# A change to a kernel

A Trainium2 kernel in raw Bass for eight cores. Each change is traced through the code before it is run; then its result is given, and at the end why.

## The inputs

From the reference program:

~~~python
kernel_name = 'mk_macaron_d1_jaxref_1024_ad44dd'
def setup_inputs(seed: int = 0):
    np.random.seed(seed)
    _w = jnp.asarray
    def _L0_attn_setup():
        import jax, jax.numpy as jnp
        import numpy as np
        EMBED_DIM = 1024
        NUM_HEADS = 16
        D_K = EMBED_DIM // NUM_HEADS
        MAX_LEN = 1024
        BATCH = 4
        SEQ = 1024
        key = jax.random.key(seed)
        ks = jax.random.split(key, 6)
        s = 1.0 / np.sqrt(EMBED_DIM)
        return {'x': jax.random.normal(ks[0], (BATCH, SEQ, EMBED_DIM), jnp.float32), 'Wq': jax.random.normal(ks[1], (EMBED_DIM, EMBED_DIM), jnp.float32) * s, 'bq': jnp.zeros((EMBED_DIM,), jnp.float32), 'Wk': jax.random.normal(ks[2], (EMBED_DIM, EMBED_DIM), jnp.float32) * s, 'bk': jnp.zeros((EMBED_DIM,), jnp.float32), 'Wv': jax.random.normal(ks[3], (EMBED_DIM, EMBED_DIM), jnp.float32) * s, 'bv': jnp.zeros((EMBED_DIM,), jnp.float32), 'Wo': jax.random.normal(ks[4], (EMBED_DIM, EMBED_DIM), jnp.float32) * s, 'bo': jnp.zeros((EMBED_DIM,), jnp.float32), 'rel_table': jax.random.normal(ks[5], (2 * MAX_LEN - 1, D_K), jnp.float32)}
    _L0_attn_in = _L0_attn_setup()
    def _L0_ffn_setup():
        import jax, jax.numpy as jnp
        import numpy as np
        DM = 1024
        NEXPERTS = 32
        EXPERTSETS = 4
        EXPERTSIZE = 32
        BATCH, SEQ = (4, 2048)
        key = jax.random.key(seed)
        k0, k1, k2, k3 = jax.random.split(key, 4)
        scale = 0.02
        x = jax.random.normal(k0, (BATCH, SEQ, DM), jnp.float32)
        controller = jax.random.normal(k1, (DM, NEXPERTS, EXPERTSETS), jnp.float32) * scale
        f1 = jax.random.normal(k2, (DM, NEXPERTS, EXPERTSETS, EXPERTSIZE), jnp.float32) * scale
        bias = jnp.zeros((NEXPERTS, EXPERTSETS, EXPERTSIZE), jnp.float32)
        f2 = jax.random.normal(k3, (NEXPERTS, EXPERTSETS, EXPERTSIZE, DM), jnp.float32) * scale
        return {'x': x, 'controller': controller, 'f1': f1, 'bias': bias, 'f2': f2}
    _L0_ffn_in = _L0_ffn_setup()
    _d = {
        "L0_attn_x": _L0_attn_in["x"],
        "L0_attn_Wq": _L0_attn_in["Wq"],
        "L0_attn_bq": _L0_attn_in["bq"],
        "L0_attn_Wk": _L0_attn_in["Wk"],
        "L0_attn_bk": _L0_attn_in["bk"],
        "L0_attn_Wv": _L0_attn_in["Wv"],
        "L0_attn_bv": _L0_attn_in["bv"],
        "L0_attn_Wo": _L0_attn_in["Wo"],
        "L0_attn_bo": _L0_attn_in["bo"],
        "L0_attn_rel_table": _L0_attn_in["rel_table"],
        "L0_ffn_controller": _L0_ffn_in["controller"],
        "L0_ffn_f1": _L0_ffn_in["f1"],
        "L0_ffn_bias": _L0_ffn_in["bias"],
        "L0_ffn_f2": _L0_ffn_in["f2"],
    }
    _x0 = _d["L0_attn_x"]
    _d["L0_attn_x"] = jax.random.normal(jax.random.fold_in(jax.random.key(seed), 1), (8, 2048, 1024), dtype=_x0.dtype)
    del _x0
    return _d
~~~

## The kernel

This version passes the check below. Parts that the changes do not touch are left out, as marked.

~~~python
import numpy as np
from contextlib import ExitStack
import concourse.bass as bass
import concourse.mybir as mybir
from concourse.bass_utils import run_bass_kernel_spmd
from concourse.ap import AP
F32 = mybir.dt.float32
AF = mybir.ActivationFunctionType
ALU = mybir.AluOpType
AX = mybir.AxisListType
S = 2048
DM = 1024
NPAIR = 8
NT = 16
NES = 128
TG = 32
FF = 32
# ... lines 18 to 44 stand in the diff
XNT = 2304
WB = XNT + 8192
QB = WB + 6144
GB = QB + 12288
SB0 = GB + 4096
XB = SB0 + 8192
YB = XB + 4096
OB = YB + 8192
BVA = OB + 1024
# ... lines 54 to 62 left out
LNB = RZB + 4
assert LNB + 4 * 16 <= SCRW
XLB = SB0
XNB = XB
NU = 16 * NPAIR
# ... lines 68 to 74 left out
def tbase(m):
    return NPAIR_TC * (m // 16) + sum(len(tchunks(k)) for k in range(m % 16))
# ... lines 77 to 87 left out
def rbase(n, hf):
    k = (n // 16) * sum(nred(q) for q in range(16)) + sum(nred(q) for q in range(n % 16))
    return k + (2 * len(segs(n % 16, 0)) if hf else 0)
def build_nc():
# ... lines 92 to 96 left out
    wot = nc.dram_tensor("wot", [DM, DM], F32, kind="ExternalInput").ap()
# ... lines 98 to 100 left out
    borep = nc.dram_tensor("borep", [128, DM], F32, kind="ExternalInput").ap()
    gttd = nc.dram_tensor("gttd", [128, 4095], F32, kind="ExternalInput").ap()
    ctrlc = nc.dram_tensor("ctrlc", [128, 1024], F32, kind="ExternalInput").ap()
    f1r = nc.dram_tensor("f1r", [DM, NES * FF], F32, kind="ExternalInput").ap()
# ... lines 105 to 110 left out
    xs1 = nc.dram_tensor("xs1", [S, DM], F32).ap()
    xs2 = nc.dram_tensor("xs2", [S, DM], F32).ap()
    aofm = nc.dram_tensor("aofm", [DM, S], F32).ap()
# ... lines 114 to 116 left out
    with ExitStack() as stack:
        SCR = stack.enter_context(nc.sbuf_tensor("SCR", [128, SCRW], F32))
        IDENT = stack.enter_context(nc.sbuf_tensor("IDENT", [128, 128], F32))
        TIE4 = stack.enter_context(nc.sbuf_tensor("TIE4", [128, 128], F32))
# ... lines 121 to 123 left out
        PS = stack.enter_context(nc.psum_tensor("PS", [128, 4096], F32))
        SB = SCR[:, :].tensor
        PSB = PS[:, :].tensor
        MKB = MASK[:, :].tensor
        def scr(lo, hi, p0=0, p1=128):
            return SCR[p0:p1, lo:hi]
        def sem(name):
            return stack.enter_context(nc.semaphore(name))
        def sems(name, n):
            return [sem(name + str(k)) for k in range(n)]
        ld, gm, cl = sem("ld"), sem("gm"), sem("cl")
        hx = sems("hx", 4)
        s_hbn, s_hmv, s_hln, s_hrd, s_h = sem("s_hbn"), sem("s_hmv"), sem("s_hln"), sem("s_hrd"), sem("s_h")
        s_hT, s_he, s_lg, s_ta, s_mx, s_pm, s_pT, s_pb = (
            sem("s_hT"), sem("s_he"), sem("s_lg"), sem("s_ta"), sem("s_mx"), sem("s_pm"), sem("s_pT"), sem("s_pb"))
        f1l, s_dp, s_da, s_dd, s_f1 = sems("f1l", 2), sem("s_dp"), sem("s_da"), sem("s_dd"), sem("s_f1")
# ... lines 140 to 148 stand in the diff
        s_xt, s_xe, xw, wl, xl = sem("s_xt"), sem("s_xe"), sems("xw", 4), sems("wl", 2), sems("xl", 2)
        s_nb, s_pq, s_qe, s_vp, s_ve = sem("s_nb"), sem("s_pq"), sem("s_qe"), sem("s_vp"), sem("s_ve")
        s_tb, s_te, gs, ps = sem("s_tb"), sem("s_te"), sems("gs", 4), sems("ps", 2)
        s_ct, s_mn, s_xp, s_tr = sem("s_ct"), sem("s_mn"), sem("s_xp"), sem("s_tr")
        ex, s_dg, s_pv, s_rc, s_rr = sems("ex", 2), sem("s_dg"), sem("s_pv"), sem("s_rc"), sem("s_rr")
        s_rz, s_oc, s_om, ow = sem("s_rz"), sem("s_oc"), sem("s_om"), sems("ow", 2)
# ... lines 155 to 175 stand in the diff
            for j in range(32):
                for b, done in ((0, s_ia), (1, s_id)):
# ... lines 178 to 184 stand in the diff
            for k in range(8):
                e.wait_ge(iw[k], 16 * 8 * (l + 1))
            for t in range(4):
                sp_inter(e, l, t)
            for t in range(NT):
                if t + 4 < NT:
                    e.wait_ge(s_cb, 16 * l + t + 1)
# ... lines 192 to 203 stand in the diff
                e.dma_start(out=AP(SB, WB + 3072 * (p % 2) + 1024 * n, [[SCRW, 128], [128, 8], [1, 128]]),
                            in_=AP(wt.tensor, 128 * p, [[DM, 128], [128 * DM, 8], [1, 128]])).then_inc(wl[p % 2], 16)
        def sp_chunk(e, ci):
            e.dma_start(out=AP(SB, XNT + 4096 * (ci % 2), [[SCRW, 128], [512, 8], [1, 512]]),
                        in_=AP(xnt.tensor, 512 * (ci % 4), [[S, 128], [128 * S, 8], [1, 512]])).then_inc(xl[ci % 2], 16)
        def sp_pos(e, n):
            q = n % 16
            j0, j1 = jwin(q)
            gn = tbase(n + 1)
            for g in range(gn - len(tchunks(q)), gn):
                e.wait_ge(gs[g % 4], 16 * (g // 4 + 1))
            if n >= 2:
                e.wait_ge(s_tr, 2 * (n - 1))
            e.dma_start(out=AP(SB, SB0 + 4096 * (n % 2) + j0, [[SCRW, 128], [2048, 2], [1, j1 - j0]]),
                        in_=AP(gsl.tensor, (n % 3) * 256 * QW + 127,
                               [[QW - 1, 128], [128 * QW, 2], [1, j1 - j0]])).then_inc(ps[n % 2], 16)
        def sp_exchange(e, n):
            e.wait_ge(s_tr, 2 * (n + 1))
            if n >= 2:
                e.wait_ge(s_pv, n - 1)
            for d in (1, 3):
                for a in range(4):
                    c = (a + d) % 4
                    e.dma_start(out=AP(SB, SCRW * 32 * c + YB + 4096 * (n % 2) + 512 * a, [[SCRW, 32], [2048, 2], [1, 512]]),
                                in_=AP(SB, SCRW * 32 * a + XB + 512 * c,
                                       [[SCRW, 32], [2048, 2], [1, 512]])).then_inc(ex[n % 2], 16)
        def sp_attn(e):
            for k in range(4):
                e.wait_ge(so0[k], 64)
            for t in range(NT):
# ... lines 234 to 243 left out
                e.dma_start(out=scr(XLB + 1024 * (t % 4), XLB + 1024 * (t % 4) + 1024),
                            in_=xs1[128 * t:128 * (t + 1), :]).then_inc(lt[t % 4], 16)
            for c in range(4):
                e.wait_ge(s_xe, 4 * (c + 1))
                e.dma_start(out=AP(xnt.tensor, 512 * c, [[S, 128], [128 * S, 8], [1, 512]]),
                            in_=AP(SB, XNT + 4096 * (c % 2), [[SCRW, 128], [512, 8], [1, 512]])).then_inc(xw[c], 16)
            for c in range(4):
                e.wait_ge(xw[c], 16)
# ... lines 252 to 286 stand in the diff
                        in_=scr(OB + 512 * (k % 2), OB + 512 * (k % 2) + 512)).then_inc(ow[k % 2], 16)
        def pool_attn(e):
            for n in range(NU):
                e.wait_ge(s_tr, 2 * (n + 1))
                if n >= 2:
                    e.wait_ge(s_pv, n - 1)
                for d in (0, 2):
                    for a in range(4):
                        c = (a + d) % 4
                        i = e.tensor_copy(AP(SB, SCRW * 32 * c + YB + 4096 * (n % 2) + 512 * a,
                                             [[SCRW, 32], [2048, 2], [1, 512]]),
                                          AP(SB, SCRW * 32 * a + XB + 512 * c, [[SCRW, 32], [2048, 2], [1, 512]]))
# ... lines 299 to 327 stand in the diff
            if m == 0:
                e.wait_ge(s_pb, 16 * l + 2 * k + 2)
            if d >= 2:
                if d % 2 == 0:
                    e.wait_ge(s_da, 32 * l + d // 2)
                else:
                    e.wait_ge(s_dd, 32 * l + d // 2)
            for t in (2 * k, 2 * k + 1):
# ... lines 336 to 343 stand in the diff
            if k == 0:
                e.wait_ge(f1l[m % 2], 16 * (4 * l + m // 2 + 1))
                e.wait_ge(s_da, 32 * l + 4 * (m + 1))
# ... lines 347 to 355 stand in the diff
        def pe_f2(e, l, j):
            if j % 4 == 0:
                e.wait_ge(s_in, 8 * l + j // 4 + 1)
# ... lines 359 to 361 left out
            if j >= 2:
                e.wait_ge(s_ia, 32 * l + j - 1)
                e.wait_ge(s_id, 32 * l + j - 1)
# ... lines 365 to 372 stand in the diff
            e.wait_ge(il[t % 4], 16 * (4 * l + t // 4 + 1))
            if t == 0:
                e.wait_ge(s_ia, 32 * (l + 1))
                e.wait_ge(s_id, 32 * (l + 1))
            if t >= 4:
                e.wait_ge(s_res, 16 * l + t - 3)
# ... lines 379 to 396 stand in the diff
                        pe_dispatch(e, l, m, k)
                    if m >= 1:
                        pe_f1(e, l, m - 1, k)
            for j in range(32):
                pe_f2(e, l, j)
            for t in range(NT):
                pe_combine(e, l, t)
        def pe_content(e, n, hf):
            p, q = n // 16, n % 16
            for b in range(2):
                for h in range(2):
                    i = e.matmul(PS[:, 1024 * h + 512 * b:1024 * h + 512 * b + 512],
# ... lines 409 to 414 left out
        def pe_table(e, m, k):
            p, q = m // 16, m % 16
            o, wd = tchunks(q)[k][1]
            g = tbase(m) + k
# ... lines 419 to 421 left out
            for h in range(2):
                i = e.matmul(PS[:, 2048 + 512 * h:2048 + 512 * h + wd],
# ... lines 424 to 431 left out
        def pe_vblock(e, v):
            p, ci, b = v // 16, v // 4, v % 4
            for m in range(8):
                x0 = XNT + 4096 * (ci % 2) + 512 * m + 128 * b
                w0 = WB + 3072 * (p % 2) + 2048 + 128 * m
                i = e.matmul(PS[:, 3072:3200], scr(x0, x0 + 128), scr(w0, w0 + 128), start=(m == 0), stop=(m == 7))
            i.then_inc(s_vp, 1)
        def pe_qk(e, ci, w, m0, m1, out):
            p = ci // 4
            for m in range(m0, m1):
                w0 = WB + 3072 * (p % 2) + 1024 * w + 128 * m
                x0 = XNT + 4096 * (ci % 2) + 512 * m
# ... lines 444 to 460 left out
        def pe_attn(e):
# ... lines 462 to 487 left out
            for n in range(NU):
# ... lines 489 to 491 left out
                if n >= 1:
                    e.wait_ge(s_mn, rbase(n, 0))
# ... lines 494 to 498 left out
                if n >= 1 and v < 16 * NPAIR:
# ... lines 500 to 503 left out
                    if n >= 2:
                        e.wait_ge(s_om, n - 1)
                    pe_vblock(e, v)
                pe_table_at(e, n, 1)
                e.wait_ge(s_mn, rbase(n, 1))
                pe_content(e, n, 1)
                pe_table_at(e, n, 2)
                if proj:
# ... lines 512 to 517 left out
                    pe_qk(e, ci, s // 2, 4 * (s % 2), 4 * (s % 2) + 4, PS[:, 3584:4096])
                pe_table_at(e, n, 3)
                if n >= 1:
                    if v < 16 * NPAIR:
                        e.wait_ge(s_ve, v + 1)
                    elif n >= 2:
# ... lines 524 to 599 stand in the diff
                k = 2 * (j % 4) + 1
# ... lines 601 to 609 stand in the diff
                                       ALU.mult, ALU.add).then_inc(s_res, 1)
        def dve_scores(e, n, hf):
            q, r = n % 16, rbase(n, hf)
# ... lines 613 to 617 left out
            for k, (a, b, far) in enumerate(sg):
                for h in range(2):
                    st = SB0 + 4096 * (n % 2) + 2048 * h
                    mn = MNB + 4 * h + 8 * (n % 2)
                    acc = scr(mn + off + k, mn + off + k + 1)
                    if off + k:
                        e.wait_ge(s_mn, r + 2 * k + h - 1)
# ... lines 625 to 627 left out
                    pc = PS[:, 1024 * h + a - 1024 * hf:1024 * h + b - 1024 * hf]
                    if far:
                        fc = FCB + 2 * (n % 3) + h
                        e.tensor_scalar(scr(st + a, st + b), pc, scr(fc, fc + 1), init, ALU.add, ALU.min,
                                        accum_out=acc).then_inc(s_mn, 1)
                    else:
                        e.tensor_tensor_reduce(scr(st + a, st + b), pc, scr(st + a, st + b), 1.0, init,
                                               ALU.add, ALU.min, acc).then_inc(s_mn, 1)
        def dve_turn(e, n, h):
# ... lines 637 to 640 left out
            e.transpose(AP(SB, XB + 2048 * h, [[SCRW, 128], [512, 4], [32, 16], [1, 32]]),
                        AP(SB, SB0 + 4096 * (n % 2) + 2048 * h,
                           [[SCRW, 128], [32, 4], [128, 16], [1, 32]])).then_inc(s_tr, 1)
        def dve_recip(e, n):
            z = ZB + 2 * (n % 2)
            e.reciprocal(scr(RZB + 2 * (n % 2), RZB + 2 * (n % 2) + 2), scr(z, z + 2)).then_inc(s_rc, 1)
            e.wait_ge(s_rc, n + 1)
# ... lines 648 to 656 stand in the diff
        def dve_v(e, v):
            p = v // 16
            v0 = QB + 6144 * (p % 2) + 4096 + 128 * (v % 16)
            e.wait_ge(s_vp, v + 1)
            e.tensor_tensor(scr(v0, v0 + 128), PS[:, 3072:3200], scr(BVA + 128 * p, BVA + 128 * p + 128),
                            ALU.add).then_inc(s_ve, 1)
        def dve_norm(e, t):
            x0 = XLB + 1024 * (t % 4)
            st = LNB + 16 * (t % 4)
            e.wait_ge(lt[t % 4], 16 * (t // 4 + 1))
            for k in range(2):
                e.bn_stats(scr(st + 6 * k, st + 6 * k + 6), scr(x0 + 512 * k, x0 + 512 * k + 512)).then_inc(s_bn, 1)
            e.wait_ge(s_bn, 2 * t + 2)
            e.bn_aggr(scr(st + 12, st + 14), scr(st, st + 12)).then_inc(s_mv, 1)
        def dve_xn(e, t):
            x0 = XLB + 1024 * (t % 4)
            st = LNB + 16 * (t % 4)
            xb = XNB + 1024 * (t % 4)
# ... lines 675 to 677 left out
            e.tensor_scalar(scr(xb, xb + 1024), scr(x0, x0 + 1024), scr(st + 12, st + 13), scr(st + 15, st + 16),
                            ALU.subtract, ALU.mult).then_inc(s_xn, 1)
        def dve_attn(e):
            dve_norm(e, 0)
            for t in range(NT + 4):
                if t + 1 < NT:
                    dve_norm(e, t + 1)
                if t < NT:
# ... lines 686 to 692 left out
            for n in range(NU):
                dve_scores(e, n, 0)
                if n >= 1 and n + 15 < 16 * NPAIR:
                    dve_v(e, n + 15)
                dve_scores(e, n, 1)
                dve_turn(e, n, 0)
                dve_turn(e, n, 1)
# ... lines 700 to 760 stand in the diff
            g = tbase(m) + k
            o, wd = tchunks(q)[k][1]
            e.wait_ge(s_tb, g + 1)
            if (q < 7 and k == len(tchunks(q)) - 1) or (q > 8 and k == 0):
                c = wd - 1 if q < 7 else 0
                e.activation(scr(FCB + 2 * (m % 3), FCB + 2 * (m % 3) + 2),
                             AP(PSB, 2048 + c, [[4096, 128], [512, 2]]), AF.Copy, scale=1.0)
            if g >= 4:
                e.wait_ge(gs[g % 4], 16 * (g // 4))
            gb = GB + 1024 * (g % 4)
            e.activation(AP(SB, gb, [[SCRW, 128], [512, 2], [1, wd]]),
                         AP(PSB, 2048, [[4096, 128], [512, 2], [1, wd]]),
                         AF.Copy, scale=1.0).then_inc(s_te, 1)
        def act_store(e, m, k):
            q = m % 16
            g = tbase(m) + k
            o, wd = tchunks(q)[k][1]
            e.wait_ge(s_te, g + 1)
            e.dma_start(out=AP(gsl.tensor, (m % 3) * 256 * QW + o, [[QW, 128], [128 * QW, 2], [1, wd]]),
                        in_=AP(SB, GB + 1024 * (g % 4), [[SCRW, 128], [512, 2], [1, wd]])).then_inc(gs[g % 4], 16)
        def act_table_at(e, n, pos, store):
            if n + 2 < NU:
# ... lines 783 to 788 left out
        def act_exp(e, n, h):
            st = SB0 + 4096 * (n % 2) + 2048 * h
# ... lines 791 to 796 left out
        def act_qk(e, ci, w, src):
# ... lines 798 to 802 left out
            if w == 0:
                e.activation(scr(dst, dst + 512), src, AF.Identity, bias=scr(NBQ + p, NBQ + p + 1),
                             scale=-0.125).then_inc(s_qe, 1)
            else:
                e.activation(scr(dst, dst + 512), src, AF.Identity, bias=scr(BKA + p, BKA + p + 1),
                             scale=1.0).then_inc(s_qe, 1)
# ... lines 809 to 812 left out
        def act_rstd(e, t):
            st = LNB + 16 * (t % 4)
            e.wait_ge(s_mv, t + 1)
            e.activation(scr(st + 14, st + 15), scr(st + 13, st + 14), AF.Ln, bias=EPS[:, 0:1],
                         scale=1.0).then_inc(s_ln, 1)
            e.wait_ge(s_ln, t + 1)
            e.activation(scr(st + 15, st + 16), scr(st + 14, st + 15), AF.Exp, scale=-0.5).then_inc(s_rd, 1)
        def act_attn(e):
            for t in range(4):
                act_rstd(e, t)
            for t in range(NT):
                c, b = t // 4, t % 4
                e.wait_ge(s_xt, t + 1)
                if b == 0 and c >= 2:
                    e.wait_ge(s_vp, 4 * (c - 1))
                    e.wait_ge(xw[c - 2], 16)
                e.activation(AP(SB, XNT + 4096 * (c % 2) + 128 * b, [[SCRW, 128], [512, 8], [1, 128]]),
                             PS[:, 1024 * (t % 2):1024 * (t % 2) + 1024], AF.Copy, scale=1.0).then_inc(s_xe, 1)
                if b == 3:
# ... lines 832 to 834 left out
                    act_qk(e, c, 0, PS[:, 3584:4096])
                    act_qk(e, c, 1, PS[:, 2048:2560])
# ... lines 837 to 840 left out
            for n in range(NU):
# ... lines 842 to 851 left out
                if p + 1 < NPAIR and s % 2 == 1:
                    act_qk(e, ci, s // 2, PS[:, 3584:4096])
                act_table_at(e, n, 3, False)
                if n >= 1:
                    act_ocopy(e, n - 1)
# ... lines 857 to 868 stand in the diff
                e.dma_start(out=IDENT[:, :], in_=identh[:, :]).then_inc(ld, 16)
                e.dma_start(out=TIE4[:, :], in_=tie4h[:, :]).then_inc(ld, 16)
                e.dma_start(out=MASK[:, :], in_=maskh[:, :]).then_inc(ld, 16)
                e.dma_start(out=F1B[:, :], in_=f1bt[:, :]).then_inc(ld, 16)
                sp_ffn(e, 0, x, xs1, so0)
                sp_attn(e)
                sp_ffn(e, 1, xs2, out, so1)
                for k in range(4):
                    e.wait_ge(so1[k], 64)
# ... lines 878 to 894 left out
            def _(e):
                e.wait_ge(ld, 64)
                e.wait_ge(gm, 1)
                act_ffn(e, 0, x, so0)
# ... lines 899 to 937 left out
~~~

## The check

Each version is built for the chip and then run in the instruction-level simulator with its race detector on. The run must end, and the outputs must be finite and agree with the reference within bounds. A version can fail by a data race, a semaphore race, a deadlock, NaN or inf, wrong values, a read of memory that it has not written, or a refusal by the build. The simulator fills memory that was never written with NaN and refuses most reads of bytes that still belong to an earlier tile. The race detector takes semaphore waits and drains, with what follows from them, as order. Queue order serves between TensorE's matmuls and transposes, except in the row-tile case below; on another engine it does not order a compute instruction's write after an earlier compute instruction's read, whatever the distance. It also counts as data races, when nothing orders them, two engines on one PSUM bank and 32-partition quadrant, reads included; two matmuls from different row tiles of one tiling mode into one bank and quadrant; and two Pool instructions in which different Q7 cores both read or both write the same 16 partitions, the cores being counted from each operand's start partition. A wait on an engine's compute instruction covers its earlier compute instructions. Most reads of SBUF or PSUM bytes last written under another tensor's name are refused, padding included.

## Change 1, to the kernel above

~~~diff
--- before.py
+++ after.py
@@ -18,27 +18,28 @@
 NG = 64
 QW = 2175
 SCRW = 56256
-HB = 0
-DT = 16384
-FW = 32768
-PB = 40960
-PTB = 45056
-CT = 47104
-HLN = 48128
-MXB = 48192
-XR = DT
-HTB = DT + 4096
-LGB = DT + 6144
+HB = (0, 37120)
+DT = (16384, 0)
+FW = ((32768, 36864), (33024, 28928))
+PB = (40960, 22784)
+PTB = (45056, 26880)
+CT = (47104, 54528)
+HLN = (48128, 55552)
+MXB = (48192, 55616)
+XR = (16384, 28928)
+HTB = (20480, 0)
+LGB = (22528, 2048)
 F2W = HB
-INB = HB + 12288
+INB = (HB[0] + 12288, HB[1] + 12288)
 ITS = DT
 XC = PB
-INTER = (DT + 8192, DT + 12288, FW, FW + 4096)
-assert MXB + 16 <= SCRW
-AOF = 0
-WOB = 16384
-XTO = 24576
-BOR = 26624
+INTER = tuple((DT[k] + 8192, DT[k] + 12288, FW[k][0], FW[k][1]) for k in range(2))
+HTP = ((0, 1024), (2048, 2048))
+LGP = ((2048, 2560), (3072, 3072))
+PTP = ((3072, 3584), (3584, 3584))
+WOB = 2304
+AOF = tuple(10496 + 2048 * p for p in range(5)) + (33024, 35072, 20736)
+BOR = 53504
 RT = 0
 RT0 = 896
 RTW = 2303
@@ -140,9 +141,9 @@
         s_fe, s_in, f2l, s_f2, s_ia, s_id = sem("s_fe"), sem("s_in"), sems("f2l", 12), sem("s_f2"), sem("s_ia"), sem("s_id")
         iw, il, cx = sems("iw", 8), sems("il", 4), sems("cx", 4)
         s_cb, s_res = sem("s_cb"), sem("s_res")
-        so0, so1, sa = sems("so0", 4), sems("so1", 4), sems("sa", 2)
+        so0, so1, sa = sems("so0", 4), sems("so1", 4), sems("sa", 4)
         gt, rt, wo = sem("gt"), sem("rt"), sem("wo")
-        oa, xt = sem("oa"), sems("xt", 2)
+        oa, xt = sem("oa"), sems("xt", 4)
         s_op, s_o1, s_o2 = sem("s_op"), sem("s_o1"), sem("s_o2")
         lt, s_bn, s_mv, s_ln, s_rd, s_xn = (
             sems("lt", 4), sem("s_bn"), sem("s_mv"), sem("s_ln"), sem("s_rd"), sem("s_xn"))
@@ -155,21 +156,34 @@
         def f2_count(l, j):
             return l * len(range(j % 12, 32, 12)) + j // 12 + 1
         def sp_ffn(e, l, src, dst, so):
-            if l == 1:
-                for k in range(2):
-                    e.wait_ge(sa[k], 16 * 8)
-            for t in range(NT):
-                if t == 2:
-                    e.dma_start(out=scr(CT, CT + 1024), in_=ctrlc[:, :]).then_inc(cl, 16)
-                if t >= 4:
-                    e.wait_ge(s_h, 16 * l + t - 3)
-                e.dma_start(out=scr(XR + 1024 * (t % 4), XR + 1024 * (t % 4) + 1024),
-                            in_=src[128 * t:128 * (t + 1), :]).then_inc(hx[t % 4], 16)
-            for m in range(8):
+            if l == 0:
+                for t in range(NT):
+                    if t == 2:
+                        e.dma_start(out=scr(CT[l], CT[l] + 1024), in_=ctrlc[:, :]).then_inc(cl, 16)
+                    if t >= 4:
+                        e.wait_ge(s_h, t - 3)
+                    e.dma_start(out=scr(XR[l] + 1024 * (t % 4), XR[l] + 1024 * (t % 4) + 1024),
+                                in_=src[128 * t:128 * (t + 1), :]).then_inc(hx[t % 4], 16)
+                sp_f1(e, l, 0)
+            else:
+                for t in range(NT):
+                    if t >= 1 and t + 3 < NT:
+                        e.wait_ge(s_h, 16 * l + t)
+                        e.wait_ge(sa[(t - 1) % 4], 16 * ((t - 1) // 4 + 1))
+                        sp_residual(e, t + 3)
+                    if t == NT - 1:
+                        e.wait_ge(s_op, NT)
+                        sp_f1(e, l, 0)
+                    e.wait_ge(s_o2, t + 1)
+                    e.dma_start(out=xs2[128 * t:128 * (t + 1), :],
+                                in_=scr(XR[l] + 1024 * (t % 4), XR[l] + 1024 * (t % 4) + 1024)).then_inc(sa[t % 4], 16)
+                e.wait_ge(s_h, 16 * (l + 1))
+                for k in range(4):
+                    e.wait_ge(sa[k], 64)
+            for m in range(1, 8):
                 if m >= 2:
                     e.wait_ge(s_f1, 64 * l + 8 * (m - 1))
-                e.dma_start(out=scr(FW + 4096 * (m % 2), FW + 4096 * (m % 2) + 4096),
-                            in_=f1r[128 * m:128 * (m + 1), :]).then_inc(f1l[m % 2], 16)
+                sp_f1(e, l, m)
             e.wait_ge(s_dp, 64 * (l + 1))
             for j in range(12):
                 sp_f2(e, l, j)
@@ -178,7 +192,7 @@
                     e.wait_ge(done, 32 * l + j + 1)
                     k = 2 * (j % 4) + b
                     e.dma_start(out=itb[256 * j + 128 * b:256 * j + 128 * b + 128, :],
-                                in_=scr(ITS + 1024 * k, ITS + 1024 * k + 1024)).then_inc(iw[k], 16)
+                                in_=scr(ITS[l] + 1024 * k, ITS[l] + 1024 * k + 1024)).then_inc(iw[k], 16)
                 if j + 12 < 32:
                     e.wait_ge(s_f2, 32 * l + j + 1)
                     sp_f2(e, l, j + 12)
@@ -192,12 +206,18 @@
                     sp_inter(e, l, t + 4)
                 e.wait_ge(s_res, 16 * l + t + 1)
                 e.dma_start(out=dst[128 * t:128 * (t + 1), :],
-                            in_=scr(XC + 1024 * (t % 4), XC + 1024 * (t % 4) + 1024)).then_inc(so[t % 4], 16)
+                            in_=scr(XC[l] + 1024 * (t % 4), XC[l] + 1024 * (t % 4) + 1024)).then_inc(so[t % 4], 16)
+        def sp_f1(e, l, m):
+            e.dma_start(out=scr(FW[l][m % 2], FW[l][m % 2] + 4096),
+                        in_=f1r[128 * m:128 * (m + 1), :]).then_inc(f1l[m % 2], 16)
+        def sp_residual(e, t):
+            e.dma_start(out=scr(XR[1] + 1024 * (t % 4), XR[1] + 1024 * (t % 4) + 1024),
+                        in_=xs1[128 * t:128 * (t + 1), :]).then_inc(xt[t % 4], 16)
         def sp_f2(e, l, j):
-            e.dma_start(out=scr(F2W + 1024 * (j % 12), F2W + 1024 * (j % 12) + 1024),
+            e.dma_start(out=scr(F2W[l] + 1024 * (j % 12), F2W[l] + 1024 * (j % 12) + 1024),
                         in_=f2r[128 * j:128 * (j + 1), :]).then_inc(f2l[j % 12], 16)
         def sp_inter(e, l, t):
-            e.dma_start(out=scr(INTER[t % 4], INTER[t % 4] + 4096),
+            e.dma_start(out=scr(INTER[l][t % 4], INTER[l][t % 4] + 4096),
                         in_=AP(itb.tensor, 4 * t * DM, [[NG * DM, 128], [1, 4096]])).then_inc(il[t % 4], 16)
         def sp_weights(e, p):
             for n, wt in enumerate((wqt, wkt, wvt)):
@@ -252,35 +272,44 @@
             e.wait_ge(s_vp, 12)
             sp_chunk(e, 4)
             sp_pos(e, 0)
-            for n in range(NU):
+            for n in range(NU - 1):
                 if n % 16 == 1 and n // 16 + 2 < NPAIR:
                     sp_weights(e, n // 16 + 2)
                 ci = n // 4 + 5
                 if n % 4 == 1 and ci < 4 * NPAIR:
                     e.wait_ge(s_vp, 4 * (ci - 1))
                     sp_chunk(e, ci)
-                if n + 1 < NU:
-                    sp_pos(e, n + 1)
-                if n % 4 == 1 and n >= 5:
+                sp_pos(e, n + 1)
+                if n % 4 == 1 and 5 <= n < 117:
                     sp_ostore(e, n // 4 - 1)
                 sp_exchange(e, n)
-            sp_ostore(e, NU // 4 - 1)
-            e.wait_ge(ow[0], 16 * NU // 8)
-            e.wait_ge(ow[1], 16 * NU // 8)
-            e.dma_start(out=scr(BOR, BOR + 1024), in_=borep[:, :]).then_inc(wo, 16)
-            for m in range(8):
-                e.dma_start(out=scr(WOB + 1024 * m, WOB + 1024 * (m + 1)),
-                            in_=wot[128 * m:128 * (m + 1), :]).then_inc(wo, 16)
-            for t in range(NT + 1):
-                if t < NT:
-                    if t >= 2:
-                        e.wait_ge(sa[t % 2], 16 * (t // 2))
-                    e.dma_start(out=scr(XTO + 1024 * (t % 2), XTO + 1024 * (t % 2) + 1024),
-                                in_=xs1[128 * t:128 * (t + 1), :]).then_inc(xt[t % 2], 16)
-                if t >= 1:
-                    e.wait_ge(s_o2, t)
-                    e.dma_start(out=xs2[128 * (t - 1):128 * t, :],
-                                in_=scr(XTO + 1024 * ((t - 1) % 2), XTO + 1024 * ((t - 1) % 2) + 1024)).then_inc(sa[(t - 1) % 2], 16)
+                if 113 <= n < 126:
+                    sp_outproj(e, n - 113)
+            for p in (5, 6):
+                sp_aof(e, p)
+            for k in range(4):
+                e.wait_ge(gs[k], 16 * len(range(k, tbase(NU), 4)))
+            for t in range(4):
+                sp_residual(e, t)
+            sp_exchange(e, NU - 1)
+        def sp_aof(e, p):
+            e.dma_start(out=scr(AOF[p], AOF[p] + 2048), in_=aofm[128 * p:128 * (p + 1), :]).then_inc(oa, 16)
+        def sp_outproj(e, k):
+            if k == 0:
+                e.wait_ge(s_vp, 16 * NPAIR)
+                e.wait_ge(s_pv, 16 * (NPAIR - 1))
+            if k < 8:
+                e.dma_start(out=scr(WOB + 1024 * k, WOB + 1024 * (k + 1)),
+                            in_=wot[128 * k:128 * (k + 1), :]).then_inc(wo, 16)
+            else:
+                sp_aof(e, k - 8)
+            if k == 4:
+                e.wait_ge(s_ve, 16 * NPAIR)
+                e.dma_start(out=scr(CT[1], CT[1] + 1024), in_=ctrlc[:, :]).then_inc(cl, 16)
+            if k == 5:
+                e.wait_ge(ow[0], 16 * 14)
+                e.wait_ge(ow[1], 16 * 14)
+                e.dma_start(out=scr(BOR, BOR + 1024), in_=borep[:, :]).then_inc(wo, 16)
         def sp_ostore(e, k):
             e.wait_ge(s_om, 4 * (k + 1))
             e.dma_start(out=aofm[128 * (k // 4):128 * (k // 4) + 128, 512 * (k % 4):512 * (k % 4) + 512],
@@ -299,29 +328,32 @@
                 i.then_inc(s_dg, 1)
         def pe_hT(e, l, t):
             e.wait_ge(s_h, 16 * l + t + 1)
-            if t >= 2:
-                e.wait_ge(s_he, 16 * l + t - 1)
+            if t >= 2 - l:
+                e.wait_ge(s_he, 16 * l + t - 1 + l)
             for m in range(8):
-                i = e.matmul(PS[:, 1024 * (t % 2) + 128 * m:1024 * (t % 2) + 128 * m + 128],
-                             scr(HB + 1024 * t + 128 * m, HB + 1024 * t + 128 * m + 128),
+                o = HTP[l][t % 2] + 128 * m
+                i = e.matmul(PS[:, o:o + 128],
+                             scr(HB[l] + 1024 * t + 128 * m, HB[l] + 1024 * t + 128 * m + 128),
                              IDENT[:, :], start=True, stop=True, is_transpose=True)
             i.then_inc(s_hT, 1)
         def pe_logits(e, l, t):
             e.wait_ge(s_he, 16 * l + t + 1)
             if t == 0:
                 e.wait_ge(cl, 16 * (l + 1))
-            if t >= 2:
-                e.wait_ge(s_ta, 16 * l + t - 1)
+            if t >= 2 - l:
+                e.wait_ge(s_ta, 16 * l + t - 1 + l)
+            elif l == 1:
+                e.wait_ge(s_om, NU)
             for m in range(8):
-                h0 = HTB + 1024 * (t % 2) + 128 * m
-                i = e.matmul(PS[:, 2048 + 512 * (t % 2):2176 + 512 * (t % 2)],
-                             scr(CT + 128 * m, CT + 128 * (m + 1)), scr(h0, h0 + 128), start=(m == 0), stop=(m == 7))
+                h0 = HTB[l] + 1024 * (t % 2) + 128 * m
+                i = e.matmul(PS[:, LGP[l][t % 2]:LGP[l][t % 2] + 128],
+                             scr(CT[l] + 128 * m, CT[l] + 128 * (m + 1)), scr(h0, h0 + 128), start=(m == 0), stop=(m == 7))
             i.then_inc(s_lg, 1)
         def pe_perm(e, l, t):
             e.wait_ge(s_pm, 16 * l + t + 1)
-            if t >= 2:
-                e.wait_ge(s_pb, 16 * l + t - 1)
-            e.matmul(PS[:, 3072 + 512 * (t % 2):3200 + 512 * (t % 2)], scr(PTB + 128 * t, PTB + 128 * (t + 1)),
+            if t >= 2 - l:
+                e.wait_ge(s_pb, 16 * l + t - 1 + l)
+            e.matmul(PS[:, PTP[l][t % 2]:PTP[l][t % 2] + 128], scr(PTB[l] + 128 * t, PTB[l] + 128 * (t + 1)),
                      IDENT[:, :], start=True, stop=True, is_transpose=True).then_inc(s_pT, 1)
         def pe_dispatch(e, l, m, k):
             d = 8 * m + k
@@ -336,8 +368,8 @@
                 for b in range(2):
                     o = 1024 * (k % 2) + 512 * b + 256 * (t % 2)
                     i = e.matmul(PS[:, o:o + 256],
-                                 scr(HB + 1024 * t + 128 * m, HB + 1024 * t + 128 * m + 128, 64 * b, 64 * b + 64),
-                                 scr(PB + 256 * t, PB + 256 * t + 256, 64 * b, 64 * b + 64),
+                                 scr(HB[l] + 1024 * t + 128 * m, HB[l] + 1024 * t + 128 * m + 128, 64 * b, 64 * b + 64),
+                                 scr(PB[l] + 256 * t, PB[l] + 256 * t + 256, 64 * b, 64 * b + 64),
                                  start=True, stop=True)
             i.then_inc(s_dp, 1)
         def pe_f1(e, l, m, k):
@@ -347,9 +379,9 @@
                 e.wait_ge(s_dd, 32 * l + 4 * (m + 1))
             for es in range(16 * k, 16 * k + 16):
                 j, a = es // 4, es % 4
-                w0 = FW + 4096 * (m % 2) + 32 * es
+                w0 = FW[l][m % 2] + 32 * es
                 i = e.matmul(PS[32 * a:32 * a + 32, 2048 + 64 * j:2112 + 64 * j], scr(w0, w0 + 32),
-                             scr(DT + 8192 * (m % 2) + 64 * es, DT + 8192 * (m % 2) + 64 * es + 64),
+                             scr(DT[l] + 8192 * (m % 2) + 64 * es, DT[l] + 8192 * (m % 2) + 64 * es + 64),
                              start=(m == 0 and j % 8 == 0), stop=(m == 7), skip_group_check=True,
                              tile_position=(0, 32 * a))
             i.then_inc(s_f1, 1)
@@ -365,8 +397,8 @@
             for nb in range(2):
                 for b in range(2):
                     o = 1024 * ((2 * j + b) % 4) + 512 * nb
-                    w0 = F2W + 1024 * (j % 12) + 512 * nb
-                    i = e.matmul(PS[:, o:o + 512], scr(INB + 128 * j, INB + 128 * j + 128, 64 * b, 64 * b + 64),
+                    w0 = F2W[l] + 1024 * (j % 12) + 512 * nb
+                    i = e.matmul(PS[:, o:o + 512], scr(INB[l] + 128 * j, INB[l] + 128 * j + 128, 64 * b, 64 * b + 64),
                                  scr(w0, w0 + 512, 64 * b, 64 * b + 64), start=True, stop=True)
             i.then_inc(s_f2, 1)
         def pe_combine(e, l, t):
@@ -379,18 +411,29 @@
             for nb in range(2):
                 for a in range(4):
                     o = 1024 * (t % 4) + 512 * nb
-                    r = INTER[t % 4] + 1024 * a + 512 * nb
-                    i = e.matmul(PS[32 * a:32 * a + 32, o:o + 512], scr(PTB + 128 * t + 32 * a, PTB + 128 * t + 32 * a + 32),
+                    r = INTER[l][t % 4] + 1024 * a + 512 * nb
+                    i = e.matmul(PS[32 * a:32 * a + 32, o:o + 512], scr(PTB[l] + 128 * t + 32 * a, PTB[l] + 128 * t + 32 * a + 32),
                                  scr(r, r + 512), start=True, stop=True, tile_position=(0, 32 * a))
             i.then_inc(s_cb, 1)
         def pe_ffn(e, l):
-            for i in range(NT + 3):
-                if i < NT:
-                    pe_hT(e, l, i)
-                if 1 <= i <= NT:
-                    pe_logits(e, l, i - 1)
-                if i >= 3:
-                    pe_perm(e, l, i - 3)
+            if l == 0:
+                for i in range(NT + 3):
+                    if i < NT:
+                        pe_hT(e, l, i)
+                    if 1 <= i <= NT:
+                        pe_logits(e, l, i - 1)
+                    if i >= 3:
+                        pe_perm(e, l, i - 3)
+            else:
+                for i in range(1, NT + 4):
+                    if 2 <= i < NT:
+                        pe_outproj(e, i)
+                    if i <= NT:
+                        pe_hT(e, l, i - 1)
+                    if 2 <= i <= NT + 1:
+                        pe_logits(e, l, i - 2)
+                    if i >= 4:
+                        pe_perm(e, l, i - 4)
             for m in range(9):
                 for k in range(8):
                     if m < 8:
@@ -524,76 +567,93 @@
                         e.wait_ge(s_om, n - 1)
                     pe_values(e, n - 1)
                 pe_table_at(e, n, 4)
+            e.wait_ge(wo, 16 * 9)
+            e.wait_ge(oa, 16 * 7)
+            e.wait_ge(s_mn, rbase(NU, 0))
+            pe_outproj(e, 0)
+            pe_outproj(e, 1)
             e.wait_ge(s_om, NU - 1)
             pe_values(e, NU - 1)
-            e.wait_ge(s_om, NU)
-            e.wait_ge(wo, 16 * 9)
-            e.wait_ge(oa, 128)
-            for t in range(NT):
-                if t >= 1:
-                    e.wait_ge(s_o2, t)
+        def pe_outproj(e, t):
+            e.wait_ge(s_om, 16 * (NPAIR - 1) + t + 1)
+            if t >= 2:
+                e.wait_ge(s_o1, t - 1)
+            for m in range(8):
                 for nb in range(2):
-                    for m in range(8):
-                        mm = e.matmul(PS[:, 2048 + 512 * nb:2560 + 512 * nb],
-                                      scr(AOF + 2048 * m + 128 * t, AOF + 2048 * m + 128 * (t + 1)),
-                                      scr(WOB + 1024 * m + 512 * nb, WOB + 1024 * m + 512 * (nb + 1)),
-                                      start=(m == 0), stop=(m == 7))
-                mm.then_inc(s_op, 1)
+                    o = 1024 * (t % 2) + 512 * nb
+                    i = e.matmul(PS[:, o:o + 512], scr(AOF[m] + 128 * t, AOF[m] + 128 * (t + 1)),
+                                 scr(WOB + 1024 * m + 512 * nb, WOB + 1024 * m + 512 * (nb + 1)),
+                                 start=(m == 0), stop=(m == 7))
+            i.then_inc(s_op, 1)
         def dve_hnorm(e, l, t):
-            x0 = XR + 1024 * (t % 4)
-            st = HLN + 16 * (t % 4)
-            e.wait_ge(hx[t % 4], 16 * (4 * l + t // 4 + 1))
+            x0 = XR[l] + 1024 * (t % 4)
+            st = HLN[l] + 16 * (t % 4)
+            if l == 0:
+                e.wait_ge(hx[t % 4], 16 * (t // 4 + 1))
+            else:
+                e.wait_ge(s_o2, t + 1)
             for k in range(2):
                 e.bn_stats(scr(st + 6 * k, st + 6 * k + 6), scr(x0 + 512 * k, x0 + 512 * k + 512)).then_inc(s_hbn, 1)
             e.wait_ge(s_hbn, 32 * l + 2 * t + 2)
             e.bn_aggr(scr(st + 12, st + 14), scr(st, st + 12)).then_inc(s_hmv, 1)
         def dve_h(e, l, t):
-            x0 = XR + 1024 * (t % 4)
-            st = HLN + 16 * (t % 4)
+            x0 = XR[l] + 1024 * (t % 4)
+            st = HLN[l] + 16 * (t % 4)
             e.wait_ge(s_hrd, 16 * l + t + 1)
-            e.tensor_scalar(scr(HB + 1024 * t, HB + 1024 * (t + 1)), scr(x0, x0 + 1024), scr(st + 12, st + 13),
+            e.tensor_scalar(scr(HB[l] + 1024 * t, HB[l] + 1024 * (t + 1)), scr(x0, x0 + 1024), scr(st + 12, st + 13),
                             scr(st + 15, st + 16), ALU.subtract, ALU.mult).then_inc(s_h, 1)
         def dve_choose(e, l, t):
-            lg, mx = LGB + 128 * (t % 2), MXB + 4 * (t % 2)
+            lg, mx = LGB[l] + 128 * (t % 2), MXB[l] + 4 * (t % 2)
             n = 16 * l + t + 1
             e.wait_ge(s_lg, n)
-            e.tensor_tensor(scr(lg, lg + 128), PS[:, 2048 + 512 * (t % 2):2176 + 512 * (t % 2)], TIE4[:, :],
+            e.tensor_tensor(scr(lg, lg + 128), PS[:, LGP[l][t % 2]:LGP[l][t % 2] + 128], TIE4[:, :],
                             ALU.add).then_inc(s_ta, 1)
             e.wait_ge(s_ta, n)
             e.reduce_max(scr(mx, mx + 4), AP(SB, lg, [[SCRW, 128], [32, 4], [1, 32]]), axis=AX.X).then_inc(s_mx, 1)
             e.wait_ge(s_mx, n)
-            e.tensor_tensor(AP(SB, PTB + 128 * t, [[SCRW, 128], [32, 4], [1, 32]]),
+            e.tensor_tensor(AP(SB, PTB[l] + 128 * t, [[SCRW, 128], [32, 4], [1, 32]]),
                             AP(SB, lg, [[SCRW, 128], [32, 4], [1, 32]]),
                             AP(SB, mx, [[SCRW, 128], [1, 4], [0, 32]]), ALU.is_equal).then_inc(s_pm, 1)
         def dve_perm(e, l, t):
             e.wait_ge(s_pT, 16 * l + t + 1)
-            e.tensor_tensor(AP(SB, PB + 256 * t, [[SCRW, 128], [128, 2], [1, 128]]),
-                            AP(PSB, 3072 + 512 * (t % 2), [[4096, 128], [0, 2], [1, 128]]),
+            e.tensor_tensor(AP(SB, PB[l] + 256 * t, [[SCRW, 128], [128, 2], [1, 128]]),
+                            AP(PSB, PTP[l][t % 2], [[4096, 128], [0, 2], [1, 128]]),
                             AP(MKB, 0, [[2, 128], [1, 2], [0, 128]]), ALU.mult).then_inc(s_pb, 1)
-        def evict_dispatch(m, k, b):
-            return (AP(SB, DT + 8192 * (m % 2) + 8 * k + 2 * b, [[SCRW, 128], [4, 2], [1, 2], [64, 128]]),
+        def evict_dispatch(l, m, k, b):
+            return (AP(SB, DT[l] + 8192 * (m % 2) + 8 * k + 2 * b, [[SCRW, 128], [4, 2], [1, 2], [64, 128]]),
                     AP(PSB, 1024 * (k % 2) + 512 * b, [[4096, 128], [256, 2], [128, 2], [1, 128]]))
         def dve_ffn(e, l):
-            dve_hnorm(e, l, 0)
-            for i in range(NT + 4):
-                if i + 1 < NT:
-                    dve_hnorm(e, l, i + 1)
-                if i < NT:
-                    dve_h(e, l, i)
-                if 2 <= i <= NT + 1:
-                    dve_choose(e, l, i - 2)
-                if i >= 4:
-                    dve_perm(e, l, i - 4)
+            if l == 0:
+                dve_hnorm(e, l, 0)
+                for i in range(NT + 4):
+                    if i + 1 < NT:
+                        dve_hnorm(e, l, i + 1)
+                    if i < NT:
+                        dve_h(e, l, i)
+                    if 2 <= i <= NT + 1:
+                        dve_choose(e, l, i - 2)
+                    if i >= 4:
+                        dve_perm(e, l, i - 4)
+            else:
+                for i in range(2, NT + 5):
+                    if 3 <= i <= NT + 2:
+                        dve_choose(e, l, i - 3)
+                    if i >= 5:
+                        dve_perm(e, l, i - 5)
+                    if i < NT:
+                        dve_outproj(e, l, i)
+                        dve_hnorm(e, l, i)
+                        dve_h(e, l, i)
             for m in range(8):
                 for k in (1, 3, 5, 7):
                     e.wait_ge(s_dp, 64 * l + 8 * m + k + 1)
                     if m >= 2 and k == 1:
                         e.wait_ge(s_f1, 64 * l + 8 * (m - 1))
-                    e.tensor_copy(*evict_dispatch(m, k, 0))
-                    e.tensor_copy(*evict_dispatch(m, k, 1)).then_inc(s_dd, 1)
+                    e.tensor_copy(*evict_dispatch(l, m, k, 0))
+                    e.tensor_copy(*evict_dispatch(l, m, k, 1)).then_inc(s_dd, 1)
             for q in range(8):
                 e.wait_ge(s_fe, 32 * l + 4 * (q + 1))
-                i4 = AP(SB, INB + 512 * q, [[SCRW, 128], [128, 4], [64, 2], [1, 64]])
+                i4 = AP(SB, INB[l] + 512 * q, [[SCRW, 128], [128, 4], [64, 2], [1, 64]])
                 e.tensor_tensor(i4, i4, AP(MKB, 0, [[2, 128], [0, 4], [1, 2], [0, 64]]), ALU.mult).then_inc(s_in, 1)
             for j in range(32):
                 e.wait_ge(s_f2, 32 * l + j + 1)
@@ -601,9 +661,9 @@
                 if j >= 4:
                     e.wait_ge(iw[k], 16 * (8 * l + j // 4))
                 o = 1024 * ((2 * j + 1) % 4)
-                e.tensor_copy(scr(ITS + 1024 * k, ITS + 1024 * k + 1024), PS[:, o:o + 1024]).then_inc(s_id, 1)
+                e.tensor_copy(scr(ITS[l] + 1024 * k, ITS[l] + 1024 * k + 1024), PS[:, o:o + 1024]).then_inc(s_id, 1)
             for t in range(NT):
-                xb = scr(XC + 1024 * (t % 4), XC + 1024 * (t % 4) + 1024)
+                xb = scr(XC[l] + 1024 * (t % 4), XC[l] + 1024 * (t % 4) + 1024)
                 e.wait_ge(s_cb, 16 * l + t + 1)
                 e.wait_ge(cx[t % 4], 16 * (4 * l + t // 4 + 1))
                 e.scalar_tensor_tensor(xb, PS[:, 1024 * (t % 4):1024 * (t % 4) + 1024], 0.5, xb,
@@ -648,9 +708,10 @@
             e.tensor_copy(AP(SB, RZR + 128 * (n % 2), [[SCRW, 128], [64, 2], [1, 64]]),
                           AP(SB, RZB + 2 * (n % 2), [[SCRW, 128], [1, 2], [0, 64]])).then_inc(s_rr, 1)
         def dve_scale(e, n):
-            o = OB + 512 * ((n // 4) % 2) + 128 * (n % 4)
+            last = n >= 16 * (NPAIR - 1)
+            o = AOF[NPAIR - 1] + 128 * (n % 16) if last else OB + 512 * ((n // 4) % 2) + 128 * (n % 4)
             e.wait_ge(s_oc, n + 1)
-            if n % 4 == 0 and n >= 8:
+            if n % 4 == 0 and n >= 8 and not last:
                 e.wait_ge(ow[(n // 4) % 2], 16 * (n // 8))
             e.tensor_tensor(scr(o, o + 128), PS[:, 3328:3456],
                             scr(OCB + 128 * (n % 2), OCB + 128 * (n % 2) + 128), ALU.mult).then_inc(s_om, 1)
@@ -700,61 +761,71 @@
                 dve_recip(e, n)
                 if n >= 1:
                     dve_scale(e, n - 1)
+            for t in range(2):
+                dve_outproj(e, 1, t)
+                dve_hnorm(e, 1, t)
+                dve_h(e, 1, t)
             dve_scale(e, NU - 1)
-            for t in range(NT):
-                xb = scr(XTO + 1024 * (t % 2), XTO + 1024 * (t % 2) + 1024)
-                e.wait_ge(s_op, t + 1)
-                e.wait_ge(xt[t % 2], 16 * (t // 2 + 1))
-                e.tensor_tensor(xb, PS[:, 2048:3072], xb, ALU.add).then_inc(s_o1, 1)
-                e.wait_ge(s_o1, t + 1)
-                e.tensor_tensor(xb, xb, scr(BOR, BOR + 1024), ALU.add).then_inc(s_o2, 1)
+        def dve_outproj(e, l, t):
+            xb = scr(XR[l] + 1024 * (t % 4), XR[l] + 1024 * (t % 4) + 1024)
+            e.wait_ge(s_op, t + 1)
+            e.wait_ge(xt[t % 4], 16 * (t // 4 + 1))
+            e.tensor_tensor(xb, PS[:, 1024 * (t % 2):1024 * (t % 2) + 1024], xb, ALU.add).then_inc(s_o1, 1)
+            e.wait_ge(s_o1, t + 1)
+            e.tensor_tensor(xb, xb, scr(BOR, BOR + 1024), ALU.add).then_inc(s_o2, 1)
         def act_hrstd(e, l, t):
-            st = HLN + 16 * (t % 4)
+            st = HLN[l] + 16 * (t % 4)
             n = 16 * l + t + 1
             e.wait_ge(s_hmv, n)
             e.activation(scr(st + 14, st + 15), scr(st + 13, st + 14), AF.Ln, bias=EPS[:, 0:1],
                          scale=1.0).then_inc(s_hln, 1)
             e.wait_ge(s_hln, n)
             e.activation(scr(st + 15, st + 16), scr(st + 14, st + 15), AF.Exp, scale=-0.5).then_inc(s_hrd, 1)
+        def act_hT(e, l, t):
+            e.wait_ge(s_hT, 16 * l + t + 1)
+            if t >= 2:
+                e.wait_ge(s_lg, 16 * l + t - 1)
+            e.activation(scr(HTB[l] + 1024 * (t % 2), HTB[l] + 1024 * (t % 2) + 1024),
+                         PS[:, HTP[l][t % 2]:HTP[l][t % 2] + 1024], AF.Copy, scale=1.0).then_inc(s_he, 1)
         def act_ffn(e, l, src, so):
-            act_hrstd(e, l, 0)
+            if l == 0:
+                act_hrstd(e, l, 0)
             for t in range(NT):
-                if t + 1 < NT:
-                    act_hrstd(e, l, t + 1)
-                e.wait_ge(s_hT, 16 * l + t + 1)
-                if t >= 2:
-                    e.wait_ge(s_lg, 16 * l + t - 1)
-                e.activation(scr(HTB + 1024 * (t % 2), HTB + 1024 * (t % 2) + 1024),
-                             PS[:, 1024 * (t % 2):1024 * (t % 2) + 1024], AF.Copy, scale=1.0).then_inc(s_he, 1)
+                if t + 1 + l < NT:
+                    act_hrstd(e, l, t + 1 + l)
+                act_hT(e, l, t)
             for m in range(8):
                 for k in (0, 2, 4, 6):
                     e.wait_ge(s_dp, 64 * l + 8 * m + k + 1)
                     if m >= 2 and k == 0:
                         e.wait_ge(s_f1, 64 * l + 8 * (m - 1))
-                    o, i = evict_dispatch(m, k, 0)
+                    o, i = evict_dispatch(l, m, k, 0)
                     e.activation(o, i, AF.Copy, scale=1.0)
-                    o, i = evict_dispatch(m, k, 1)
+                    o, i = evict_dispatch(l, m, k, 1)
                     e.activation(o, i, AF.Copy, scale=1.0).then_inc(s_da, 1)
             e.wait_ge(s_f1, 64 * (l + 1))
             for j in range(32):
-                e.activation(AP(SB, INB + 128 * j, [[SCRW, 128], [64, 2], [1, 64]]),
+                e.activation(AP(SB, INB[l] + 128 * j, [[SCRW, 128], [64, 2], [1, 64]]),
                              AP(PSB, 2048 + 64 * j, [[4096, 128], [0, 2], [1, 64]]),
                              AF.Relu, bias=F1B[:, j:j + 1], scale=1.0).then_inc(s_fe, 1)
+            if l == 1:
+                for k in range(4):
+                    e.wait_ge(sa[k], 64)
             for t in range(4):
-                act_residual(e, src, t)
+                act_residual(e, l, src, t)
             for j in range(32):
                 e.wait_ge(s_f2, 32 * l + j + 1)
                 k = 2 * (j % 4)
                 if j >= 4:
                     e.wait_ge(iw[k], 16 * (8 * l + j // 4))
                 o = 1024 * ((2 * j) % 4)
-                e.activation(scr(ITS + 1024 * k, ITS + 1024 * k + 1024), PS[:, o:o + 1024],
+                e.activation(scr(ITS[l] + 1024 * k, ITS[l] + 1024 * k + 1024), PS[:, o:o + 1024],
                              AF.Copy, scale=1.0).then_inc(s_ia, 1)
             for t in range(4, NT):
                 e.wait_ge(so[t % 4], 16 * (t // 4))
-                act_residual(e, src, t)
-        def act_residual(e, src, t):
-            e.dma_start(out=scr(XC + 1024 * (t % 4), XC + 1024 * (t % 4) + 1024),
+                act_residual(e, l, src, t)
+        def act_residual(e, l, src, t):
+            e.dma_start(out=scr(XC[l] + 1024 * (t % 4), XC[l] + 1024 * (t % 4) + 1024),
                         in_=src[128 * t:128 * (t + 1), :]).then_inc(cx[t % 4], 16)
         def act_table(e, m, k):
             q = m % 16
@@ -857,12 +928,9 @@
                 act_table_at(e, n, 3, True)
                 act_table_at(e, n, 4, False)
                 act_table_at(e, n, 4, True)
+            act_hrstd(e, 1, 0)
+            act_hrstd(e, 1, 1)
             act_ocopy(e, NU - 1)
-            e.wait_ge(ow[0], 16 * NU // 8)
-            e.wait_ge(ow[1], 16 * NU // 8)
-            for m in range(8):
-                e.dma_start(out=scr(AOF + 2048 * m, AOF + 2048 * (m + 1)),
-                            in_=aofm[128 * m:128 * (m + 1), :]).then_inc(oa, 16)
         with nc.Block() as block:
             @block.sync
             def _(e):
~~~

### Trace

1. Hunks, in order.
- Constants: FFN buffers become pairs indexed by `l`. Layer 1 uses HB 37120, DT 0, FW 33024/28928, PB 22784, PTB 26880, CT 54528, HLN 55552, MXB 55616, XR 28928, HTB 0, LGB 2048, plus PSUM columns HTP/LGP/PTP; WOB, AOF and BOR move.
- `sa` and `xt` grow to four semaphores.
- `sp_ffn`: layer 1 prefetches residuals, stores xs2 and loads f1. `sp_attn`: `sp_outproj`, `sp_aof`, and the last exchange is peeled.
- PE: hT/logits/perm use one PSUM buffer in layer 1; `pe_outproj` is woven in.
- DVE: `dve_outproj` feeds `dve_hnorm`; `dve_scale` writes AOF[7] for the last pair.
- ACT: rstd of tiles 0 and 1 moves ahead of the last ocopy; the aofm loads leave ACT.

2. Layer 0 addresses. INTER[0] = 24576, 28672, 32768, 36864, and XR/HTB/LGB = 16384/20480/22528: all the old values. PSUM columns for l=0 are 0/1024, 2048/2560, 3072/3584, as before. The waits with `2 - l` reduce to the old ones.

3. Attention map: XNT 2304, WB 10496, QB 16640, GB 28928, SB0 33024, XB 41216, YB 45312, OB 53504, BVA 54528. WOB (2304..10496) is XNT. AOF 0-2 are WB; AOF 3, 4 and 7 (16640..22784) are pair 6's Q/K/V; AOF 5 and 6 (33024..37120) are SB0 buffer 0. BOR is OB, CT[1] is BVA, XR[1] is GB, and HB[1] runs from SB0 buffer 1 through XB and YB to 53504.

4. Are the SP loads early? At n=113, k=0 waits `s_vp` 128 and `s_pv` 112. Vblock 127 runs at n=112, and values(111) in the same iteration, so both arrive and cover XNT, WB and pair 6 readers. CT[1] at k=4 waits `s_ve` 128, after the last BVA read. BOR at k=5 waits both `ow` at 16*14; `sp_ostore` runs for n=5..113, k=0..27, fourteen on each parity. All stores are issued by n=113, so the wait is attainable, and the aofm loads at k=8..12 follow it.

5. AOF 5 and 6 load after the loop. `sp_exchange(e, 126)` waited `s_tr` 254, so both turns of unit 126 have read SB0 buffer 0; unit 127 uses buffer 1. `oa` receives 5+2 increments of 16, equal to 112; `wo` receives 8+1, equal to 144.

6. AOF[7] by DVE: `dve_scale(112)` waits `s_oc` 113, behind values 112 and so behind every read of pair 6's V. `pe_outproj(t)` waits `s_om` 112+t+1, exactly column block t. The `ow` wait is skipped only where OB is not written.

7. XR[1] over GB: SP waits each `gs[k]` for its whole count over `tbase(NU)` before four `sp_residual` loads. The staging reads have landed.

8. Tail of attention, for deadlock. PE needs wo, oa and `s_mn` `rbase(NU, 0)`, then outproj 0 and 1 (`s_om` 113, 114), then values(127). DVE reaches scale(126) inside n=127, then outproj 0. ACT leaves its loop and takes rstd 0 and 1, then ocopy(127). SP issues residuals before exchange 127, which needs `s_tr` 256 and `s_pv` 126. DVE's outproj 0 and 1 do not need values(127), while scale(127), behind them, does. No cycle. PSUM 0..2047 was last read by scores, covered by `s_mn`.

9. Does h(1,0) overwrite live SB0 buffer 1? `dve_h` writes 37120..38144, read by turn(127) on the same DVE. DVE queue order would not suffice, but `dve_h` waits `s_hrd` from ACT, which waited `s_hmv` from a DVE instruction after that turn. Rows t=4..15 fall on XB and YB: those are written after scale(127), whose `s_oc` 128 follows values(127), and hence exchange and Pool copies.

10. HLN[1] for t=0,1 is 55552..55584, among small attention scalars whose addresses are in the left-out lines. BVA ends at 55552. DVE gets there after `s_op`, hence after all `s_mn`, and after the turns. t=2 and later, and MXB, follow scale(127). No printed line shows a conflict; exact neighbours cannot be checked.

11. SP's layer-1 loop. t=0: wait `s_o2` 1, store on sa[0]. t=1: `s_h` 17 and sa[0] 16, then residual 4 into slot 0. t=12: `s_h` 28, sa[3] 48, residual 15 into slot 3. t=15: `s_op` 16 lets f1 overwrite 33024..37120, as PE has finished AOF 5 and 6. f1 m=1 over XR waits `s_h` 32 and all sa at 64. Four stores per sa give 64.

12. Woven loops. PE i=2: outproj(2) needs `s_o1` 1, hT(1) needs `s_h` 18 and `s_he` 17, logits(0) needs `s_om` 128. DVE i=3: choose(0), outproj(3). PE i=5: outproj(5), hT(4), which needs he(3); ACT t=3 first needs rstd(5), so hnorm(5), so DVE i=5: choose(2) and perm(0), both supplied at PE i=4, then outproj(5), already issued before hT(4). It turns. Last: PE i=19 perm(15), DVE i=20 perm(15).

13. Single PSUM buffers. hT in banks 4-5 waits he(t-1); logits in bank 6 waits ta(t-1); perm in bank 7 waits pb(t-1). First uses: hT(0) waits `s_h` 17, which came through ACT's rstd, later than its table reads. Logits(0) has `s_om` NU against the ocopy/scale readers of bank 6. Bank 7's last qk read precedes ACT's hT, reached by `s_he`. Outproj waits `s_o1` t-1, covering the read two tiles back.

14. Into dispatch: would it overwrite outproj 14 and 15 in banks 0-3 unread? PE has passed perm(15), whose `s_pm` 32 comes from choose(15) at DVE i=18, after outproj 15. f1's banks 4-7 are clear because dispatch k=7 waited `s_pb` 32.

15. DT[1] 0..16384 covers HTB, LGB, WOB and AOF 0-2. Evictions wait `s_dp`, behind all PE reads, and through `s_pb` behind DVE's LGB reads. HTB's first write over the table columns waits `s_hT`, a PE instruction after every table. PB and PTB over pair 7 are written after `s_pT` and `s_lg`, behind values(127). XC[1] loads wait `s_f1` 128 and sa 64, so xs2 is complete. INB[1] and F2W[1] meet at 49408 without overlap.

16. HLN slot reuse: hnorm(t) waits `s_o2`, raised by a DVE instruction after h(t-4), so the earlier reads are covered. Each DVE add has at most one PSUM input, and no Pool operand is new.

17. No fault found. The riskiest access is h(1,t) over SB0/XB/YB, closed by `e.wait_ge(s_hrd, 16 * l + t + 1)` and the `s_oc` wait in scale(127). The unseen scalar addresses under HLN[1] remain the residual doubt. Forecast: it passes.

Verdict before the run: it passes the check (chance of passing: 81 in 100).

### Result

The version passed the check. It also gave the right result on a Trainium2 chip.

## Why change 1 passed

A near version failed with a data race:

~~~text
PsumBankConflict: PSUM bank conflict (core 0): PE WRITE(PS) and the earlier DVE READ(PS) both use PSUM bank 6, partitions 0-31, and nothing orders them: the earlier instruction is DVE instruction #2354 and engine PE is only synchronized with DVE instructions through #2352.
Prior Instruction I-22116 : DVE TensorTensor out=[dt.float32@SCR_set+2048:[[56256, 128], [1, 128]]] in=[dt.float32@PS_set+3072:[[4096, 128], [1, 128]], dt.float32@TIE4_set:[[128, 128], [1, 128]]] op=AluOpType.add  update:S[s_ta]++1
[cut]
~~~

From that version to this one:

~~~diff
--- before.py
+++ after.py
@@ -36,6 +36,6 @@
 INTER = tuple((DT[k] + 8192, DT[k] + 12288, FW[k][0], FW[k][1]) for k in range(2))
 HTP = ((0, 1024), (2048, 2048))
-LGP = ((2048, 2560), (3072, 3456))
-PTP = ((3072, 3584), (3584, 3712))
+LGP = ((2048, 2560), (3072, 3072))
+PTP = ((3072, 3584), (3584, 3584))
 WOB = 2304
 AOF = tuple(10496 + 2048 * p for p in range(5)) + (33024, 35072, 20736)
@@ -341,6 +341,8 @@
             if t == 0:
                 e.wait_ge(cl, 16 * (l + 1))
-            if t >= 2:
-                e.wait_ge(s_ta, 16 * l + t - 1)
+            if t >= 2 - l:
+                e.wait_ge(s_ta, 16 * l + t - 1 + l)
+            elif l == 1:
+                e.wait_ge(s_om, NU)
             for m in range(8):
                 h0 = HTB[l] + 1024 * (t % 2) + 128 * m
@@ -350,6 +352,6 @@
         def pe_perm(e, l, t):
             e.wait_ge(s_pm, 16 * l + t + 1)
-            if t >= 2:
-                e.wait_ge(s_pb, 16 * l + t - 1)
+            if t >= 2 - l:
+                e.wait_ge(s_pb, 16 * l + t - 1 + l)
             e.matmul(PS[:, PTP[l][t % 2]:PTP[l][t % 2] + 128], scr(PTB[l] + 128 * t, PTB[l] + 128 * (t + 1)),
                      IDENT[:, :], start=True, stop=True, is_transpose=True).then_inc(s_pT, 1)
@@ -635,12 +637,12 @@
             else:
                 for i in range(2, NT + 5):
+                    if 3 <= i <= NT + 2:
+                        dve_choose(e, l, i - 3)
+                    if i >= 5:
+                        dve_perm(e, l, i - 5)
                     if i < NT:
                         dve_outproj(e, l, i)
                         dve_hnorm(e, l, i)
                         dve_h(e, l, i)
-                    if 3 <= i <= NT + 2:
-                        dve_choose(e, l, i - 3)
-                    if i >= 5:
-                        dve_perm(e, l, i - 5)
             for m in range(8):
                 for k in (1, 3, 5, 7):
~~~

Layer 1 has only bank 6 (columns 3072..3583) for logits and bank 7 for permutation transposes, so PE could easily write a bank that DVE is still reading. The near version's `LGP` of 3072 and 3456 gave separate columns but one bank, and its wait `16 * l + t - 1` released logits(t) after choose(t-2). The logits(t) matmul could therefore run beside choose(t-1).

The message matches. The DVE read is at `PS_set+3072` with `TIE4_set`, and its output `SCR_set+2048` is `LGB[1]` for an even tile. The part shown does not print the PE instruction, but the code settles it. In layer 1 PE writes bank 6 with logits, f1, f2 and combine; f1, and f2 and combine after it, come behind `s_pb` 32, and logits(t+2) waits for choose(t)'s add, so the unordered write is the next tile's logits matmul. Its `s_he` wait reaches, through ACT's rstd, only the `bn_aggr` that the near version's DVE order puts two instructions ahead of the add, which fits #2352 against #2354.

The deciding rule comes from the Trainium skill's PSUM page and the message: two engines on one bank and quadrant need an order, whatever the columns.

Here `if t >= 2 - l:` with `e.wait_ge(s_ta, 16 * l + t - 1 + l)` makes logits(1) wait for 17, choose(0)'s own add. The diff also moves choose and perm ahead of outproj in DVE's loop. That alone would order logits(t) after choose(t-1) through `s_he` for t up to 13, because ACT's rstd(t+2) comes ahead of hT(t); tiles 14 and 15 rest on the `s_ta` wait. `pe_perm` does the same with `s_pb` for bank 7; a race there in the near version is likely, not run. For t=0, `e.wait_ge(s_om, NU)` orders PE after scale(127), which reads `PS[:, 3328:3456]` in bank 6; logits(0)'s `s_he` wait already implies that order, since ACT's rstd(2) comes ahead of hT(0) and needs hnorm(2), which follows scale(127) on DVE. The chip result agrees for this version.

The trace in hindsight. The forecast was right. Step 13 decided it: it states the ta(t-1), pb(t-1) and `s_om` NU waits that keep banks 6 and 7 safe. Step 17 ranked h(1,t) over SB0/XB/YB as riskiest, and the near version shows bank 6 was the tighter place.

Step 15 is false in "DT[1] 0..16384 covers HTB, LGB, WOB and AOF 0-2": `AOF[2]` is 14592..16640, so 256 columns lie outside. Its ordering argument stands.

The scalar neighbours of `HLN[1]` in step 10 rested on left-out lines; the pass shows no conflict found there. Step 12's no-deadlock trace is borne out by the run ending.

To carry over. When double-buffered PSUM outputs are squeezed into one bank, count buffers by bank and quadrant, and check that each matmul waits for the previous tile's reader and, at the first tile, for the preceding phase's last reader.
